# A change to a kernel

A Trainium2 kernel in Tile for eight cores. Each change is traced through the code before it is run; then its result is given, and at the end why.

## The inputs

From the reference program:

~~~python
kernel_name = 'mk_perceiver_d1_seqx_r4_9ce5fa'
~~~

The reference program's inputs, by name, type and shape, before any split over the cores:

~~~text
x: bfloat16 [2, 256, 256]
ctx_1024: bfloat16 [2, 4096, 256]
L0_xattn_Wq: bfloat16 [256, 1024]
L0_xattn_bq: bfloat16 [1024]
L0_xattn_Wk: bfloat16 [256, 1024]
L0_xattn_bk: bfloat16 [1024]
L0_xattn_Wv: bfloat16 [256, 1024]
L0_xattn_bv: bfloat16 [1024]
L0_xattn_Wo: bfloat16 [1024, 256]
L0_xattn_bo: bfloat16 [256]
L0_attn_W_q: bfloat16 [256, 256]
L0_attn_W_k: bfloat16 [256, 256]
L0_attn_W_v: bfloat16 [256, 256]
L0_attn_W_o: bfloat16 [256, 256]
L0_attn_W_down_kv: bfloat16 [256, 64]
L0_attn_W_up_k: bfloat16 [64, 256]
L0_attn_W_up_v: bfloat16 [64, 256]
L0_ffn_w_gate: bfloat16 [704, 256]
L0_ffn_w_up: bfloat16 [704, 256]
L0_ffn_w_down: bfloat16 [256, 704]
~~~

## The kernel

This version passes the check below. Lines that stand in the diff are not repeated here, as marked.

~~~python
import numpy as np
import concourse.bass as bass
from concourse import mybir
BF = mybir.dt.bfloat16
F32 = mybir.dt.float32
I32 = mybir.dt.int32
ACTF = mybir.ActivationFunctionType
ALU = mybir.AluOpType
AX = mybir.AxisListType
PE = mybir.EngineType.PE
ALL8 = [list(range(8))]
B = ("core_a",)
def input_shard_spec():
    four = ("core_b", "hbm")
    eight = ("core_a", "core_b", "hbm")
    return {
        "x": ("core_a", None, None),
        "ctx_1024": ("core_a", None, None),
        "L0_xattn_Wq": (None, four),
        "L0_xattn_Wk": (None, four),
        "L0_xattn_Wv": (None, four),
        "L0_xattn_bq": (four,),
        "L0_xattn_bk": (four,),
        "L0_xattn_bv": (four,),
        "L0_ffn_w_gate": (eight, None),
        "L0_ffn_w_up": (eight, None),
        "L0_ffn_w_down": (eight, None),
    }
def kernel(tc, ins, outs):
    nc = tc.nc
    x = ins["x"][0]
    ctx = ins["ctx_1024"][0]
    out = outs[0]
    pid_sp = nc.sync.partition_id()
    own_sp = (pid_sp & 3) * 64
    pid_v = nc.vector.partition_id()
    own_v = (pid_v & 3) * 64
    grp_v = nc.s_assert_within(pid_v & 4, 0, 4)
    t = np.arange(256, dtype=np.float32)
    dec = np.exp(-0.01 * np.abs(t[:, None] - t[None, :])).astype(np.float32) / 16.0
    dec = dec.reshape(2, 128, 4, 64).transpose(2, 1, 0, 3)
    dec_d = nc.inline_tensor(np.ascontiguousarray(dec.reshape(4 * 128, 128)), name="decay_tab")
    hm = (np.arange(128)[:, None] // 16 == np.arange(8)[None, :]).astype(np.float32)
    hm_d = nc.inline_tensor(np.ascontiguousarray(hm), name="headmask_tab")
    with (
        tc.sbuf_pool(name="sb", bufs=1) as sb,
        tc.sbuf_pool(name="wk", bufs=3) as wk,
        tc.psum_pool(name="psc", bufs=2) as psc,
        tc.psum_pool(name="ppj", bufs=1) as ppj,
        tc.psum_pool(name="pav", bufs=1) as pav,
# ... lines 51 to 82 stand in the diff
        nc.sync.dma_start(out=x_own[:], in_=x[bass.ds(own_sp, 64), :])
        dect = T([128, 2, 64], F32, "dect")
# ... lines 85 to 117 stand in the diff
            nc.vector.bn_stats(out=st[:n], in_=src)
# ... lines 119 to 213 stand in the diff
            with tc.collective(replica_groups=ALL8, shared_outs=[oTe[p][:]], sems=1) as cc:
                (recv,) = cc.sems
                inc = cc.remote_dma_broadcast_einops(oTe[p][:], oTm[p][:], remote_sem=recv, repeat="R p f -> S p R f")
                cc.wait_inc(recv, inc, acquire=[oTe[p][:]])
            nc.vector.tensor_copy(oT[:, :, p, :], oTe[p][:, bass.ds(grp_v, 4), :])
        def fp4(dst, src, n, nb, w, eng2, name):
            am = w.tile([128, nb], F32, name=name + "_am")
            sc = w.tile([128, nb], F32, name=name + "_sc")
            iv = w.tile([128, nb], F32, name=name + "_iv")
# ... lines 223 to 254 stand in the diff
                (recv,) = cc.sems
                inc = cc.remote_dma_broadcast_einops(wTe[:], wTm[:], remote_sem=recv, repeat="R p f -> S p R f")
                cc.wait_inc(recv, inc, acquire=[wTe[:]])
        kk = T([128, 2, 256], BF, "kk")
# ... lines 259 to 315 stand in the diff
        oT_own = T([128, 4, 2, 64], BF, "oT_own")
        for p in range(2):
            nc.vector.tensor_copy(oT_own[:, :, p, :], oT[:, :, p, bass.ds(own_v, 64)])
        xn1 = T([128, 2, 256], BF, "xn1")
# ... lines 320 to 332 stand in the diff
        xn1To = T([128, 2, 64], BF, "xn1To")
        nc.vector.tensor_copy(xn1To[:], xn1T[:, :, bass.ds(own_v, 64)])
        x1o = T([64, 256], F32, "x1o")
        p1o = psc.tile([64, 256], F32, name="ps_x1o", tag="sc")
        for n, (c, p) in enumerate(ks):
            nc.tensor.matmul(p1o[:], oT_own[:, c, p, :], wo[:, 2 * c + p, :], start=(n == 0), stop=(n == 7))
        nc.vector.tensor_tensor(x1o[:], p1o[:], xres_own[:], ALU.add)
        krT = T([128, 2, 256], BF, "krT")
        qb = T([128, 2, 8, 64], BF, "qb")
        pk = ppj.tile([128, 2, 256], F32, name="ps_kr", tag="pj")
        for m in range(2):
# ... lines 344 to 350 stand in the diff
        for m in range(2):
            nc.vector.tensor_tensor(qb[:, m], pq[:, m, :].unsqueeze(1).broadcast_to([128, 8, 64]),
                                    hmask[:].unsqueeze(2).broadcast_to([128, 8, 64]), ALU.mult)
        pv = ppj.tile([128, 2, 256], F32, name="ps_vr", tag="pj")
        for kt in range(2):
# ... lines 356 to 375 stand in the diff
        for e in range(2):
            r = slice(64 * e, 64 * e + 64)
            nc.vector.reciprocal(rc2[r], po2[r, :, 17 * e + 16 : 17 * e + 17])
            nc.vector.tensor_tensor(o2n[r], po2[r, :, 17 * e : 17 * e + 16], rc2[r].broadcast_to([64, 8, 16]), ALU.mult)
        pt2 = ppj.tile([128, 128], BF, name="ps_t2", tag="pj")
# ... lines 381 to 387 stand in the diff
        nc.vector.tensor_tensor(x2o[:], pw2[:], x1o[:], ALU.add)
# ... lines 389 to 395 stand in the diff
            nc.tensor.transpose(ptx[:, k, :], xqf[:, 128 * k : 128 * k + 128], ident[:64, :64])
        xqT = T([128, 2, 64], BF, "xqT")
        nc.vector.tensor_copy(xqT[:], ptx[:])
        pg = psc.tile([128, 2, 512], F32, name="ps_gu", tag="sc")
        for a in range(2):
            for k in range(2):
                for h in range(2):
                    nc.tensor.matmul(pg[64 * h : 64 * h + 64, a, 0:352].rearrange("p (r i) -> p r i", r=4), xqT[:, k, :],
                                     wTe[:, 4 * h : 4 * h + 4, (2 * a + k) * 88 : (2 * a + k) * 88 + 88],
                                     start=(k == 0), stop=(k == 1), skip_group_check=True)
        eg = T([128, 352], F32, "eg")
        nc.scalar.activation(eg[:], pg[:, 0, 0:352], ACTF.Exp, scale=-1.0)
        gs = T([128, 352], F32, "gs")
        nc.scalar.copy(gs[:], pg[:, 0, 0:352])
        nc.vector.tensor_scalar(eg[:], eg[:], 1.0, None, ALU.add)
        nc.vector.reciprocal(eg[:], eg[:])
        hh = T([128, 22, 16], F32, "hh")
        hf = hh[:].rearrange("p b s -> p (b s)")
# ... lines 414 to 420 stand in the diff
            sz = 128 if c < 2 else 96
            nc.tensor.transpose(pth[:sz, c, :], hqf[:, 128 * c : 128 * c + sz], ident[:])
# ... lines 423 to 429 stand in the diff
                             wTe[:sz, :, 352 + 32 * ch : 352 + 32 * ch + 32], start=(n == 0), stop=(n == 5))
        res = T([64, 256], BF, "res")
        nc.vector.tensor_tensor(res[:], pdn[:], x2o[:], ALU.add)
        fin = T([64, 8, 256], BF, "fin")
        with tc.collective(replica_groups=ALL8, shared_outs=[fin[:]], sems=1) as cc:
            (recv,) = cc.sems
            inc = cc.remote_dma_broadcast_einops(fin[:], res[:], remote_sem=recv, repeat="R p f -> S p R f")
            cc.wait_inc(recv, inc, acquire=[fin[:]])
        nc.sync.dma_start(out=out.rearrange("b (r p) e -> p (b r) e", p=64), in_=fin[:])
~~~

## The check

Each version is built for the chip and then run in the instruction-level simulator with its race detector on. The run must end, and the outputs must be finite and agree with the reference within bounds. A version can fail by a data race, a semaphore race, a deadlock, NaN or inf, wrong values, a read of memory that it has not written, or a refusal by the build. The simulator fills memory that was never written with NaN and refuses most reads of bytes that still belong to an earlier tile. Tile gives a tile its slot at its first write; tiles of one tag take their slots in the order in which the code first writes them, while other ready work may be reordered; a deadlock over slots is found when the kernel is built. The race detector takes semaphore waits and drains, with what follows from them, as order. Queue order serves between TensorE's matmuls and transposes, except in the row-tile case below; on another engine it does not order a compute instruction's write after an earlier compute instruction's read, whatever the distance. It also counts as data races, when nothing orders them, two engines on one PSUM bank and 32-partition quadrant, reads included; two matmuls from different row tiles of one tiling mode into one bank and quadrant; and two Pool instructions in which different Q7 cores both read or both write the same 16 partitions, the cores being counted from each operand's start partition. A wait on an engine's compute instruction covers its earlier compute instructions. Most reads of SBUF or PSUM bytes last written under another tensor's name are refused, padding included.

## Change 1, to the kernel above

~~~diff
--- before.py
+++ after.py
@@ -51,32 +51,49 @@
     ):
         def T(shape, dt, name):
             return sb.tile(shape, dt, name=name)
-        x_sb = T([128, 2, 256], BF, "x_sb")
-        nc.sync.dma_start(out=x_sb[:], in_=x.rearrange("(t p) e -> p t e", p=128))
-        wq = T([128, 2, 256], BF, "wq")
-        nc.scalar.dma_start(out=wq[:], in_=ins["L0_xattn_Wq"].rearrange("(k p) n -> p k n", p=128))
-        ctx_v = ctx.rearrange("(p t) e -> p t e", p=128)
-        cx = [T([128, 8, 256], BF, f"cx{i}") for i in range(4)]
-        nc.sync.dma_start(out=cx[0][:], in_=ctx_v[:, 0:8, :])
-        w_k = T([128, 4, 256], BF, "w_k")
-        w_v = T([128, 4, 256], BF, "w_v")
-        for h in range(2):
-            nc.scalar.dma_start(out=w_k[64 * h : 64 * h + 64], in_=ins["L0_xattn_Wk"].rearrange("(k p) n -> p k n", p=64))
-        for h in range(2):
-            nc.scalar.dma_start(out=w_v[64 * h : 64 * h + 64], in_=ins["L0_xattn_Wv"].rearrange("(k p) n -> p k n", p=64))
-        for i in range(1, 4):
-            nc.sync.dma_start(out=cx[i][:], in_=ctx_v[:, 8 * i : 8 * i + 8, :])
+        warm = T([128, 512], BF, "warm")
+        nc.vector.memset(warm[:], 0.0)
+        eps = T([128, 1], F32, "eps")
+        nc.vector.memset(eps[:], 1e-5)
+        ident = T([128, 128], BF, "ident")
+        nc.gpsimd.memset(ident[:], 1.0)
+        nc.gpsimd.affine_select(out=ident[:], in_=ident[:], pattern=[[-1, 128]], compare_op=ALU.is_equal, fill=0.0, base=0, channel_multiplier=1)
+        vext = T([128, 2, 32, 130], BF, "vext")
+        for e in range(2):
+            nc.gpsimd.memset(vext[:, :, :, 65 * e + 64 : 65 * e + 65], 1.0)
+        v2 = T([128, 2, 16, 17], BF, "v2")
+        nc.gpsimd.memset(v2[:, :, :, 16:17], 1.0)
+        def load_kp(name, src, eng):
+            tl = T([128, 2, 256], BF, name)
+            eng.dma_start(out=tl[:], in_=src.rearrange("(k p) n -> p k n", p=128))
+            return tl
+        x_sb = load_kp("x_sb", x, nc.scalar)
+        w_k = load_kp("w_k", ins["L0_xattn_Wk"], nc.scalar)
+        w_v = load_kp("w_v", ins["L0_xattn_Wv"], nc.scalar)
+        wq = load_kp("wq", ins["L0_xattn_Wq"], nc.scalar)
+        nc.scalar.preload_act_table_set("natural_log_exp_and_others")
+        cxT = [T([128, 2, 512], BF, f"cxT{i}") for i in range(8)]
+        for i in range(8):
+            nc.sync.dma_start_transpose(cxT[i][:], ctx[512 * i : 512 * i + 512, :])
         bq = T([128, 2], BF, "bq")
         bv = T([128, 2], BF, "bv")
         with nc.allow_non_contiguous_dma(reason="small"):
-            nc.scalar.dma_start(out=bq[:], in_=ins["L0_xattn_bq"].rearrange("(k p) -> p k", p=128))
-            nc.scalar.dma_start(out=bv[:], in_=ins["L0_xattn_bv"].rearrange("(k p) -> p k", p=128))
+            nc.gpsimd.dma_start(out=bq[:], in_=ins["L0_xattn_bq"].rearrange("(k p) -> p k", p=128))
+            nc.gpsimd.dma_start(out=bv[:], in_=ins["L0_xattn_bv"].rearrange("(k p) -> p k", p=128))
         wf = T([88, 3, 256], BF, "wf")
         nc.gpsimd.dma_start(out=wf[:, 0, :], in_=ins["L0_ffn_w_gate"][:, :])
         nc.gpsimd.dma_start(out=wf[:, 1, :], in_=ins["L0_ffn_w_up"][:, :])
         nc.gpsimd.dma_start(out=wf[:, 2, :], in_=ins["L0_ffn_w_down"][:, :].flatten().rearrange("(p f) -> p f", p=88))
+        ak = load_kp("ak", ins["L0_attn_W_k"], nc.sync)
+        av_ = load_kp("av_", ins["L0_attn_W_v"], nc.sync)
+        adn = T([128, 2, 64], BF, "adn")
+        nc.sync.dma_start(out=adn[:], in_=ins["L0_attn_W_down_kv"].rearrange("(k p) n -> p k n", p=128))
+        auk = T([64, 256], BF, "auk")
+        nc.sync.dma_start(out=auk[:], in_=ins["L0_attn_W_up_k"][:, :])
+        auv = T([64, 256], BF, "auv")
+        nc.sync.dma_start(out=auv[:], in_=ins["L0_attn_W_up_v"][:, :])
         wo = T([128, 8, 256], BF, "wo")
-        nc.scalar.dma_start(out=wo[:], in_=ins["L0_xattn_Wo"].rearrange("(k p) n -> p k n", p=128))
+        nc.sync.dma_start(out=wo[:], in_=ins["L0_xattn_Wo"].rearrange("(k p) n -> p k n", p=128))
         bo = T([128, 256], BF, "bo")
         nc.sync.dma_start(out=bo[:], in_=ins["L0_xattn_bo"][:].partition_broadcast(128))
         x_own = T([64, 256], BF, "x_own")
@@ -85,33 +102,19 @@
         nc.sync.dma_start(out=dect[:], in_=dec_d[bass.ds(own_sp * 2, 128), :].rearrange("p (t q) -> p t q", t=2))
         hmask = T([128, 8], F32, "hmask")
         nc.sync.dma_start(out=hmask[:], in_=hm_d[:, :])
-        def load_kp(name, src):
-            tl = T([128, 2, 256], BF, name)
-            nc.sync.dma_start(out=tl[:], in_=src.rearrange("(k p) n -> p k n", p=128))
-            return tl
-        aq = load_kp("aq", ins["L0_attn_W_q"])
-        ak = load_kp("ak", ins["L0_attn_W_k"])
-        av_ = load_kp("av_", ins["L0_attn_W_v"])
-        adn = T([128, 2, 64], BF, "adn")
-        nc.sync.dma_start(out=adn[:], in_=ins["L0_attn_W_down_kv"].rearrange("(k p) n -> p k n", p=128))
-        auk = T([64, 256], BF, "auk")
-        nc.sync.dma_start(out=auk[:], in_=ins["L0_attn_W_up_k"][:, :])
-        auv = T([64, 256], BF, "auv")
-        nc.sync.dma_start(out=auv[:], in_=ins["L0_attn_W_up_v"][:, :])
-        ao = T([128, 2, 256], BF, "ao")
-        for pr in range(8):
-            nc.gpsimd.dma_start(out=ao[16 * pr : 16 * pr + 16], in_=ins["L0_attn_W_o"][32 * pr : 32 * pr + 32, :].rearrange("(e d) n -> d e n", e=2))
-        ident = T([128, 128], BF, "ident")
-        nc.gpsimd.memset(ident[:], 1.0)
-        nc.gpsimd.affine_select(out=ident[:], in_=ident[:], pattern=[[-1, 128]], compare_op=ALU.is_equal, fill=0.0, base=0, channel_multiplier=1)
-        eps = T([128, 1], F32, "eps")
-        nc.vector.memset(eps[:], 1e-5)
-        vext = T([128, 2, 32, 130], BF, "vext")
-        for e in range(2):
-            nc.gpsimd.memset(vext[:, :, :, 65 * e + 64 : 65 * e + 65], 1.0)
-        v2 = T([128, 2, 16, 17], BF, "v2")
-        nc.gpsimd.memset(v2[:, :, :, 16:17], 1.0)
-        def layernorm_stats(src, n, name):
+        aq = load_kp("aq", ins["L0_attn_W_q"], nc.sync)
+        ao = load_kp("ao", ins["L0_attn_W_o"], nc.sync)
+        def stats2(src, name):
+            st = wk.tile([128, 2, 6], F32, name=name + "_st")
+            mv = wk.tile([128, 2, 2], F32, name=name + "_mv")
+            rs = wk.tile([128, 2], F32, name=name + "_rs")
+            for i in range(2):
+                nc.vector.bn_stats(out=st[:, i], in_=src(i))
+                nc.vector.bn_aggr(out=mv[:, i], in_=st[:, i])
+            nc.scalar.activation(rs[:], mv[:, :, 1], ACTF.Ln, bias=eps[:])
+            nc.scalar.activation(rs[:], rs[:], ACTF.Exp, scale=-0.5)
+            return mv, rs
+        def layernorm(dst, src, n, name):
             st = wk.tile([128, 6], F32, name=name + "_st")
             mv = wk.tile([128, 2], F32, name=name + "_mv")
             rs = wk.tile([128, 1], F32, name=name + "_rs")
@@ -119,95 +122,75 @@
             nc.vector.bn_aggr(out=mv[:n], in_=st[:n])
             nc.scalar.activation(rs[:n], mv[:n, 1:2], ACTF.Ln, bias=eps[:n])
             nc.scalar.activation(rs[:n], rs[:n], ACTF.Exp, scale=-0.5)
-            return mv, rs
-        def layernorm(dst, src, n, name):
-            mv, rs = layernorm_stats(src, n, name)
             nc.vector.tensor_scalar(dst, src, mv[:n, 0:1], rs[:n, 0:1], ALU.subtract, ALU.mult)
-        xn = T([128, 2, 256], BF, "xn")
-        for i in range(2):
-            layernorm(xn[:, i, :], x_sb[:, i, :], 128, f"ln1{i}")
-        xnT = T([128, 2, 256], BF, "xnT")
-        ps = psc.tile([128, 2, 256], BF, name="ps_xt", tag="sc")
-        for i in range(2):
-            for k in range(2):
-                nc.tensor.transpose(ps[:, k, 128 * i : 128 * i + 128], xn[:, i, 128 * k : 128 * k + 128], ident[:])
-        nc.vector.tensor_copy(xnT[:], ps[:])
-        bq8 = T([128, 2], F32, "bq8")
-        nc.vector.tensor_scalar(bq8[:], bq[:], 0.125, None, ALU.mult)
-        bvf = T([128, 2], F32, "bvf")
-        nc.vector.tensor_copy(bvf[:], bv[:])
-        qT = T([128, 2, 256], BF, "qT")
-        psq = psc.tile([128, 2, 256], F32, name="ps_q", tag="sc")
-        for p in range(2):
-            for k in range(2):
-                nc.tensor.matmul(psq[:, p, :], wq[:, k, 128 * p : 128 * p + 128], xnT[:, k, :], start=(k == 0), stop=(k == 1))
-        for p in range(2):
-            nc.scalar.activation(qT[:, p, :], psq[:, p, :], ACTF.Identity, bias=bq8[:, p : p + 1], scale=0.125)
-        cxT = T([128, 4, 16, 128], BF, "cxT")
-        kT = [T([128, 16, 2, 128], BF, f"kT{p}") for p in range(2)]
-        def transposes(i2):
-            pt = ppj.tile([128, 2, 4, 128], BF, name="ps_t", tag="pj")
-            for s in range(2):
-                for c in range(4):
-                    for e in range(2):
-                        kt = 4 * i2 + 2 * s + e
-                        nc.tensor.transpose(pt[64 * e : 64 * e + 64, s, c, :], cx[kt // 8][:, kt % 8, 64 * c : 64 * c + 64], ident[:])
-            nc.vector.tensor_copy(cxT[:, :, 2 * i2 : 2 * i2 + 2, :].rearrange("p c s k -> p s c k"), pt[:])
-        def kproj(p, j):
-            pt = ppj.tile([128, 2, 4, 128], F32, name="ps_k", tag="pj")
-            for c in range(4):
-                for e in range(2):
-                    r = slice(64 * e, 64 * e + 64)
-                    nc.tensor.matmul(pt[:, e], w_k[r, c, 128 * p : 128 * p + 128], cxT[r, c, 4 * j : 4 * j + 4, :], start=(c == 0), stop=(c == 3))
-            nc.vector.tensor_copy(kT[p][:, 4 * j : 4 * j + 4, :, :].rearrange("p s e k -> p e s k"), pt[:])
-        def vproj(p, j):
-            pt = ppj.tile([128, 2, 4, 128], F32, name="ps_v", tag="pj")
-            for s in range(4):
-                for c in range(4):
-                    for e in range(2):
-                        r = slice(64 * e, 64 * e + 64)
-                        nc.tensor.matmul(pt[:, e, s, :], cxT[r, c, 4 * j + s, :], w_v[r, c, 128 * p : 128 * p + 128], start=(c == 0), stop=(c == 3))
-            for e in range(2):
-                dst = vext[:, p, 8 * j + e : 8 * j + 8 : 2, :].rearrange("p s (h d) -> p s h d", h=2)[:, :, :, 0:64]
-                nc.vector.tensor_copy(dst, pt[:, e].rearrange("p s (h d) -> p s h d", h=2))
+        pj = ppj.tile([128, 2, 2, 256], F32, name="pj", tag="pj")
+        kT = [T([128, 32, 128], BF, f"kT{p}") for p in range(2)]
+        unit_no = [0]
+        def slot():
+            unit_no[0] += 1
+            return pj[:, :, unit_no[0] % 2, :]
+        def evac(eng, dst, src):
+            if eng is nc.scalar:
+                eng.copy(dst, src)
+            else:
+                eng.tensor_copy(dst, src)
+        R = [slice(0, 64), slice(64, 128)]
+        def kproj(p, i, eng=None):
+            pt = slot()
+            w = w_k[:, :, 128 * p : 128 * p + 128]
+            for sw in range(2):
+                for k in range(2):
+                    for r in range(2):
+                        b = r ^ sw
+                        nc.tensor.matmul(pt[:, b], w[R[r], k], cxT[i][R[r], k, 256 * b : 256 * b + 256],
+                                         start=(sw == 0 and k == 0), stop=(sw == 1 and k == 1), skip_group_check=True)
+            evac(eng or nc.vector, kT[p][:, 4 * i : 4 * i + 4, :].rearrange("p (b t) k -> p b (t k)", b=2), pt)
+        def vproj(p, i, eng=None):
+            pt = slot()
+            w = w_v[:, :, 128 * p : 128 * p + 128]
+            for t in range(2):
+                for sw in range(2):
+                    for k in range(2):
+                        for r in range(2):
+                            b = r ^ sw
+                            nc.tensor.matmul(pt[:, b, 128 * t : 128 * t + 128], cxT[i][R[r], k, 256 * b + 128 * t : 256 * b + 128 * t + 128], w[R[r], k],
+                                             start=(sw == 0 and k == 0), stop=(sw == 1 and k == 1), skip_group_check=True)
+            dst = vext[:, p, 4 * i : 4 * i + 4, :].rearrange("p s (h d) -> p s h d", h=2)[:, :, :, 0:64]
+            evac(eng or nc.vector, dst.rearrange("p (b t) h d -> p b t h d", b=2), pt.rearrange("p b (t h d) -> p b t h d", t=2, h=2))
         pex = {}
         def scores(p, s):
             pt = psc.tile([128, 2, 2, 256], F32, name="ps_s", tag="sc")
             for k in range(2):
                 for e in range(2):
-                    r = slice(64 * e, 64 * e + 64)
-                    nc.tensor.matmul(pt[:, e, k, :], kT[p][r, s, k, :], qT[r, p, :], start=True, stop=True)
-            ex = wk.tile([128, 2, 2, 256], BF, name="ex", tag="ex")
+                    nc.tensor.matmul(pt[:, e, k, :], kT[p][R[e], 2 * s + k, :], qT[R[e], p, :], start=True, stop=True)
+            ex = wk.tile([128, 2, 2, 256], BF, name="ex", tag="ex", bufs=4)
             nc.scalar.activation(ex[:], pt[:], ACTF.Exp)
             pex[(p, s)] = ex
         acc = {}
         def avmm(p, s):
             if s == 0:
-                acc[p] = [pav.tile([128, 2, 2, 65], F32, name=f"acc{r}", tag=f"acc{r}") for r in range(2)]
+                acc[p] = pav.tile([128, 2, 512], F32, name="acc", tag="acc")
             ex = pex.pop((p, s))
             for k in range(2):
                 for e in range(2):
-                    for qt in range(2):
+                    for sw in range(2):
                         for r in range(2):
-                            rr = slice(64 * r, 64 * r + 64)
-                            first = s == 0 and k == 0 and e == 0 and qt == 0
+                            qt = r ^ sw
+                            first = s == 0 and k == 0 and e == 0 and sw == 0
                             last = s == 15 and k == 1
-                            nc.tensor.matmul(acc[p][r][:, qt, e, :], ex[rr, e, k, 128 * qt : 128 * qt + 128],
-                                             vext[rr, p, 2 * s + k, 65 * e : 65 * e + 65], start=first, stop=last, skip_group_check=True)
+                            nc.tensor.matmul(acc[p][:, qt, 65 * e : 65 * e + 65], ex[R[r], e, k, 128 * qt : 128 * qt + 128],
+                                             vext[R[r], p, 2 * s + k, 65 * e : 65 * e + 65], start=first, stop=last, skip_group_check=True)
         oTm = [T([128, 256], BF, f"oTm{p}") for p in range(2)]
         def finish_pair(p):
-            s0 = wk.tile([128, 2, 2, 65], F32, name="os0")
-            s1 = wk.tile([128, 2, 2, 65], F32, name="os1")
             rec = wk.tile([128, 2, 2, 1], F32, name="orec")
             on = wk.tile([128, 2, 2, 64], BF, name="on")
-            nc.scalar.copy(s0[:], acc[p][0][:])
-            nc.vector.tensor_tensor(s1[:], s0[:], acc[p][1][:], ALU.add)
-            nc.vector.reciprocal(rec[:], s1[:, :, :, 64:65])
-            nc.vector.tensor_tensor(on[:], s1[:, :, :, 0:64], rec[:].broadcast_to([128, 2, 2, 64]), ALU.mult)
-            po = ppj.tile([128, 2, 128], BF, name="ps_o", tag="pj")
+            a = acc[p][:, :, 0:130].rearrange("p t (e d) -> p t e d", e=2)
+            nc.vector.reciprocal(rec[:], a[:, :, :, 64:65])
+            nc.vector.tensor_tensor(on[:], a[:, :, :, 0:64], rec[:].broadcast_to([128, 2, 2, 64]), ALU.mult)
+            po = pj[:, 0, p, 0:128].bitcast(BF).rearrange("p (t q) -> p t q", t=2)
             for qt in range(2):
                 nc.tensor.transpose(po[:, qt, :], on[:, qt].rearrange("p e d -> p (e d)"), ident[:])
-            nc.vector.tensor_scalar(oTm[p][:], po[:].rearrange("p t q -> p (t q)"), bvf[:, p : p + 1], None, ALU.add)
+            nc.vector.tensor_scalar(oTm[p][:], po.rearrange("p t q -> p (t q)"), bvf[:, p : p + 1], None, ALU.add)
         oTe = [T([128, 8, 256], BF, f"oTe{p}") for p in range(2)]
         oT = T([128, 4, 2, 256], BF, "oT")
         def exchange(p):
@@ -223,32 +206,40 @@
             xq = w.tile([128, nb, 16], F32, name=name + "_x")
             m = w.tile([128, nb, 16], F32, name=name + "_m")
             nc.vector.tensor_reduce(out=am[:n], in_=src, axis=AX.X, op=ALU.max, apply_absolute_value=True)
+            yield
             nc.vector.tensor_scalar(sc[:n], am[:n], 1.0 / 6.0, 1e-12, ALU.mult, ALU.max)
             nc.vector.reciprocal(iv[:n], sc[:n])
             nc.vector.tensor_scalar(iv[:n], iv[:n], 1.0 - 2.0**-22, None, ALU.mult)
             eng2.tensor_tensor(xq[:n], src, iv[:n].unsqueeze(2).broadcast_to([n, nb, 16]), ALU.mult)
+            yield
+            yield
+            yield
             nc.vector.tensor_scalar(m[:n].bitcast(I32), xq[:n].bitcast(I32), 0x7F800000, None, ALU.bitwise_and)
+            yield
             nc.vector.tensor_scalar(m[:n], m[:n], 1.0, 1.5 * 2.0**22, ALU.max, ALU.mult)
             eng2.tensor_tensor(xq[:n], xq[:n], m[:n], ALU.add)
             eng2.tensor_tensor(xq[:n], xq[:n], m[:n], ALU.subtract)
             eng2.tensor_tensor(dst, xq[:n], sc[:n].unsqueeze(2).broadcast_to([n, nb, 16]), ALU.mult)
+            yield
         wfq = T([88, 3, 256], BF, "wfq")
-        fp4(wfq[:].rearrange("p a (b s) -> p (a b) s", s=16), wf[:].rearrange("p a (b s) -> p (a b) s", s=16), 88, 48, sb, nc.gpsimd, "wq4")
         dn_d = nc.dram_tensor("dn_scratch", [88, 256], BF, kind="Internal")
-        nc.sync.dma_start(out=dn_d[:, :], in_=wfq[:, 2, :])
         wdq = T([32, 704], BF, "wdq")
-        nc.sync.dma_start(out=wdq[:], in_=dn_d[:, :].flatten().rearrange("(p f) -> p f", p=32))
         wTm = T([128, 544], BF, "wTm")
         nc.gpsimd.memset(wTm[:], 0.0)
         wTe = T([128, 8, 544], BF, "wTe")
         CH = [(0, 128), (128, 128), (352, 128), (480, 128), (256, 96), (608, 96)]
+        def quant_weights():
+            yield from fp4(wfq[:].rearrange("p a (b s) -> p (a b) s", s=16), wf[:].rearrange("p a (b s) -> p (a b) s", s=16), 88, 48, sb, nc.gpsimd, "wq4")
+            nc.sync.dma_start(out=dn_d[:, :], in_=wfq[:, 2, :])
+            nc.sync.dma_start(out=wdq[:], in_=dn_d[:, :].flatten().rearrange("(p f) -> p f", p=32))
         def ffn_weights():
-            pt = ppj.tile([128, 544], BF, name="ps_w", tag="pj")
+            pt = pj[:, 0].rearrange("p a b -> p (a b)").bitcast(BF)
             for a in range(2):
                 for k in range(2):
-                    nc.tensor.transpose(pt[:, (2 * a + k) * 88 : (2 * a + k) * 88 + 88], wfq[:, a, 128 * k : 128 * k + 128], ident[:88, :88])
-            for c, (st, sz) in enumerate(CH):
-                nc.tensor.transpose(pt[:sz, 352 + 32 * c : 352 + 32 * c + 32], wdq[:, st : st + sz], ident[:32, :32])
+                    c0 = (2 * a + k) * 88
+                    nc.tensor.transpose(pt[:, c0 : c0 + 88], wfq[:, a, 128 * k : 128 * k + 128], ident[:88, :88])
+            for n, (i0, sz) in enumerate(CH):
+                nc.tensor.transpose(pt[:sz, 352 + 32 * n : 384 + 32 * n], wdq[:, i0 : i0 + sz], ident[:32, :32])
             nc.vector.tensor_copy(wTm[:, 0:480], pt[:, 0:480])
             nc.vector.tensor_copy(wTm[0:96, 480:544], pt[0:96, 480:544])
             with tc.collective(replica_groups=ALL8, shared_outs=[wTe[:]], sems=1) as cc:
@@ -259,57 +250,78 @@
         vv = T([128, 2, 256], BF, "vv")
         def latent_weights():
             sT = sb.tile([128, 2, 256], BF, name="sT")
-            pt = ppj.tile([128, 2, 256], F32, name="ps_l", tag="pj")
+            pt = pj[:, 0]
             for j in range(2):
                 for i in range(2):
                     nc.tensor.matmul(pt[:, j, 128 * i : 128 * i + 128], ak[:, i, 128 * j : 128 * j + 128], ident[:], start=True, stop=False, skip_group_check=True)
                     nc.tensor.matmul(pt[:, j, 128 * i : 128 * i + 128], av_[:, i, 128 * j : 128 * j + 128], ident[:], start=False, stop=True, skip_group_check=True)
-            nc.vector.tensor_copy(sT[:], pt[:])
+            nc.vector.tensor_copy(sT[:], pt)
             aT = sb.tile([64, 256], BF, name="aT")
-            pt2 = ppj.tile([64, 256], F32, name="ps_l2", tag="pj")
+            pt2 = pj[0:64, 1, 0]
             for j in range(2):
-                nc.tensor.matmul(pt2[:], adn[:, j, :], sT[:, j, :], start=(j == 0), stop=(j == 1))
-            nc.vector.tensor_copy(aT[:], pt2[:])
-            for dst, up in ((kk, auk), (vv, auv)):
-                pt3 = ppj.tile([128, 2, 256], F32, name="ps_l3", tag="pj")
+                nc.tensor.matmul(pt2, adn[:, j, :], sT[:, j, :], start=(j == 0), stop=(j == 1))
+            nc.vector.tensor_copy(aT[:], pt2)
+            for n, (dst, up) in enumerate(((kk, auk), (vv, auv))):
+                pt3 = pj[:, n]
                 for i in range(2):
                     nc.tensor.matmul(pt3[:, i, :], aT[:, 128 * i : 128 * i + 128], up[:], start=True, stop=True)
-                nc.vector.tensor_copy(dst[:], pt3[:])
+                evac(nc.scalar if n else nc.vector, dst[:], pt3)
         xres = T([128, 2, 256], F32, "xres")
         xres_own = T([64, 256], F32, "xres_own")
-        for i in range(2):
-            nc.gpsimd.tensor_tensor(xres[:, i, :], x_sb[:, i, :], bo[:], ALU.add)
-        nc.gpsimd.tensor_tensor(xres_own[:], x_own[:], bo[:64], ALU.add)
+        xn = T([128, 2, 256], BF, "xn")
+        xnT = T([128, 2, 256], BF, "xnT")
+        bq8 = T([128, 2], F32, "bq8")
+        bvf = T([128, 2], F32, "bvf")
+        qT = T([128, 2, 256], BF, "qT")
+        units = [(f, p, i) for p in range(2) for i in range(8) for f in (kproj, vproj)]
+        def unit(n, eng=None):
+            if n < 32:
+                f, p, i = units[n]
+                f(p, i, eng)
         with tc.manual_schedule(engines={PE}):
-            transposes(0)
-            transposes(1)
-            kproj(0, 0)
-            vproj(0, 0)
-            for g in range(8):
-                p, j = divmod(g, 4)
-                for u in range(4):
-                    s = 4 * j + u
-                    scores(p, s)
-                    if g < 7:
-                        np_, nj = divmod(g + 1, 4)
-                        if u == 0 and g < 3:
-                            transposes(2 * nj)
-                        if u == 1:
-                            if g < 3:
-                                transposes(2 * nj + 1)
-                            kproj(np_, nj)
-                        if u == 2:
-                            vproj(np_, nj)
-                    if s > 0:
-                        avmm(p, s - 1)
-                    elif p > 0:
-                        avmm(p - 1, 15)
-                        finish_pair(p - 1)
-                        exchange(p - 1)
-                if g == 4:
+            wps = psc.tile([128, 512], F32, name="ps_warm", tag="sc")
+            for _ in range(8):
+                nc.tensor.matmul(wps[:], warm[:, 0:128], warm[:], start=True, stop=True)
+            mv, rs = stats2(lambda i: x_sb[:, i, :], "ln1")
+            for i in range(2):
+                nc.vector.tensor_scalar(xn[:, i, :], x_sb[:, i, :], mv[:, i, 0:1], rs[:, i : i + 1], ALU.subtract, ALU.mult)
+            unit(0, nc.scalar)
+            ps = psc.tile([128, 2, 256], BF, name="ps_xt", tag="sc")
+            for i in range(2):
+                for k in range(2):
+                    nc.tensor.transpose(ps[:, k, 128 * i : 128 * i + 128], xn[:, i, 128 * k : 128 * k + 128], ident[:])
+            nc.vector.tensor_copy(xnT[:], ps[:])
+            nc.vector.tensor_scalar(bq8[:], bq[:], 0.125, None, ALU.mult)
+            unit(1, nc.scalar)
+            psq = psc.tile([128, 2, 256], F32, name="ps_q", tag="sc")
+            for p in range(2):
+                for k in range(2):
+                    nc.tensor.matmul(psq[:, p, :], wq[:, k, 128 * p : 128 * p + 128], xnT[:, k, :], start=(k == 0), stop=(k == 1))
+            nc.scalar.activation(qT[:, 0, :], psq[:, 0, :], ACTF.Identity, bias=bq8[:, 0:1], scale=0.125)
+            nc.vector.tensor_scalar(qT[:, 1, :], psq[:, 1, :], 0.125, bq8[:, 1:2], ALU.mult, ALU.add)
+            unit(2)
+            unit(3)
+            nc.vector.tensor_copy(bvf[:], bv[:])
+            bg = quant_weights()
+            for n in range(32):
+                p, s = divmod(n, 16)
+                scores(p, s)
+                unit(n + 4)
+                if n:
+                    avmm(*divmod(n - 1, 16))
+                if n == 16:
+                    finish_pair(0)
+                    exchange(0)
+                if n >= 3:
+                    next(bg, None)
+                if n == 4:
+                    for i in range(2):
+                        nc.gpsimd.tensor_tensor(xres[:, i, :], x_sb[:, i, :], bo[:], ALU.add)
+                    nc.gpsimd.tensor_tensor(xres_own[:], x_own[:], bo[:64], ALU.add)
+                if n == 28:
+                    ffn_weights()
+                if n == 30:
                     latent_weights()
-                if g == 5:
-                    ffn_weights()
             avmm(1, 15)
             finish_pair(1)
             exchange(1)
@@ -320,13 +332,15 @@
         x1 = T([128, 2, 256], F32, "x1")
         xn1T = T([128, 2, 256], BF, "xn1T")
         ks = [(c, p) for p in range(2) for c in range(4)]
-        pst = ppj.tile([128, 2, 256], BF, name="ps_xt1", tag="pj")
+        pst = psc.tile([128, 2, 256], BF, name="ps_xt1", tag="sc")
+        p1 = [psc.tile([128, 256], F32, name=f"ps_x1{i}", tag="sc") if i else pav.tile([128, 256], F32, name="ps_x10", tag="acc") for i in range(2)]
         for i in range(2):
-            p1 = pav.tile([128, 256], F32, name=f"ps_x1{i}", tag=f"acc{i}")
             for n, (c, p) in enumerate(ks):
-                nc.tensor.matmul(p1[:], oT[:, c, p, 128 * i : 128 * i + 128], wo[:, 2 * c + p, :], start=(n == 0), stop=(n == 7))
-            nc.vector.tensor_tensor(x1[:, i, :], p1[:], xres[:, i, :], ALU.add)
-            layernorm(xn1[:, i, :], x1[:, i, :], 128, f"ln2{i}")
+                nc.tensor.matmul(p1[i][:], oT[:, c, p, 128 * i : 128 * i + 128], wo[:, 2 * c + p, :], start=(n == 0), stop=(n == 7))
+            nc.vector.tensor_tensor(x1[:, i, :], p1[i][:], xres[:, i, :], ALU.add)
+        mv, rs = stats2(lambda i: x1[:, i, :], "ln2")
+        for i in range(2):
+            nc.vector.tensor_scalar(xn1[:, i, :], x1[:, i, :], mv[:, i, 0:1], rs[:, i : i + 1], ALU.subtract, ALU.mult)
             for k in range(2):
                 nc.tensor.transpose(pst[:, k, 128 * i : 128 * i + 128], xn1[:, i, 128 * k : 128 * k + 128], ident[:])
         nc.vector.tensor_copy(xn1T[:], pst[:])
@@ -344,7 +358,7 @@
             for k in range(2):
                 nc.tensor.matmul(pk[:, m, :], kk[:, k, 128 * m : 128 * m + 128], xn1T[:, k, :], start=(k == 0), stop=(k == 1))
         nc.scalar.copy(krT[:], pk[:])
-        pq = pav.tile([128, 2, 64], F32, name="ps_q2", tag="acc0")
+        pq = pav.tile([128, 2, 64], F32, name="ps_q2", tag="acc")
         for m in range(2):
             for k in range(2):
                 nc.tensor.matmul(pq[:, m, :], aq[:, k, 128 * m : 128 * m + 128], xn1To[:, k, :], start=(k == 0), stop=(k == 1))
@@ -356,20 +370,18 @@
             for k in range(2):
                 nc.tensor.matmul(pv[:, kt, :], xn1T[:, k, 128 * kt : 128 * kt + 128], vv[:, k, :], start=(k == 0), stop=(k == 1))
         nc.scalar.copy(v2[:, :, :, 0:16], pv[:].rearrange("p t (h d) -> p t h d", h=16))
-        e2 = T([128, 2, 2, 8, 64], BF, "e2")
+        e2 = T([128, 2, 8, 2, 64], BF, "e2")
         for m in range(2):
             for kt in range(2):
                 pss = psc.tile([128, 8, 64], F32, name="ps_s2", tag="sc")
                 nc.tensor.matmul(pss[:].rearrange("p h q -> p (h q)"), krT[:, m, 128 * kt : 128 * kt + 128], qb[:, m].rearrange("p h q -> p (h q)"), start=True, stop=True)
                 sd = wk.tile([128, 8, 64], F32, name="sd")
                 nc.vector.tensor_tensor(sd[:], pss[:], dect[:, kt, :].unsqueeze(1).broadcast_to([128, 8, 64]), ALU.mult)
-                nc.scalar.activation(e2[:, m, kt], sd[:], ACTF.Exp)
-        po2 = pav.tile([128, 8, 34], F32, name="ps_o2", tag="acc1")
+                nc.scalar.activation(e2[:, kt, :, m, :], sd[:], ACTF.Exp)
+        po2 = pav.tile([128, 8, 34], F32, name="ps_o2", tag="acc")
         for pr in range(8):
-            m, hh = divmod(2 * pr, 8)
             for kt in range(2):
-                nc.tensor.matmul(po2[:, pr, :], e2[:, m, kt, hh : hh + 2, :].rearrange("p h q -> p (h q)"),
-                                 v2[:, kt, 2 * pr : 2 * pr + 2, :].rearrange("p h d -> p (h d)"),
+                nc.tensor.matmul(po2[:, pr, :], e2[:, kt, pr].rearrange("p m q -> p (m q)"), v2[:, kt, pr : 16 : 8, :],
                                  start=(kt == 0), stop=(kt == 1))
         o2n = T([128, 8, 16], BF, "o2n")
         rc2 = T([128, 8, 1], F32, "rc2")
@@ -381,7 +393,7 @@
         nc.tensor.transpose(pt2[:], o2n[:].rearrange("p a d -> p (a d)"), ident[:])
         o2T = T([128, 128], BF, "o2T")
         nc.vector.tensor_copy(o2T[:], pt2[:])
-        pw2 = pav.tile([64, 256], F32, name="ps_w2", tag="acc0")
+        pw2 = pav.tile([64, 256], F32, name="ps_w2", tag="acc")
         for e in range(2):
             nc.tensor.matmul(pw2[:], o2T[:, 64 * e : 64 * e + 64], ao[:, e, :], start=(e == 0), stop=(e == 1))
         x2o = T([64, 256], F32, "x2o")
@@ -389,7 +401,8 @@
         xn2 = T([64, 16, 16], F32, "xn2")
         layernorm(xn2[:].rearrange("p b s -> p (b s)"), x2o[:], 64, "ln3")
         xq = T([64, 16, 16], BF, "xq")
-        fp4(xq[:], xn2[:], 64, 16, sb, nc.vector, "xq4")
+        for _ in fp4(xq[:], xn2[:], 64, 16, sb, nc.vector, "xq4"):
+            pass
         ptx = ppj.tile([128, 2, 64], BF, name="ps_xq", tag="pj")
         xqf = xq[:].rearrange("p b s -> p (b s)")
         for k in range(2):
@@ -414,7 +427,8 @@
         nc.vector.tensor_tensor(eg[:], eg[:], gs[:], ALU.mult)
         nc.vector.tensor_tensor(hf, pg[:, 1, 0:352], eg[:], ALU.mult)
         hq = T([128, 22, 16], BF, "hq")
-        fp4(hq[:], hh[:], 128, 22, sb, nc.vector, "hq4")
+        for _ in fp4(hq[:], hh[:], 128, 22, sb, nc.vector, "hq4"):
+            pass
         hqf = hq[:].rearrange("p b s -> p (b s)")
         pth = ppj.tile([128, 3, 128], BF, name="ps_h", tag="pj")
         for c in range(3):
@@ -423,7 +437,7 @@
         hT = T([128, 3, 128], BF, "hT")
         nc.vector.tensor_copy(hT[:, 0:2], pth[:, 0:2])
         nc.scalar.copy(hT[:96, 2], pth[:96, 2])
-        pdn = pav.tile([64, 256], F32, name="ps_dn", tag="acc0")
+        pdn = pav.tile([64, 256], F32, name="ps_dn", tag="acc")
         order = [(0, 0, 0, 128), (1, 0, 1, 128), (2, 1, 0, 128), (3, 1, 1, 128), (4, 0, 2, 96), (5, 1, 2, 96)]
         for n, (ch, half, c, sz) in enumerate(order):
             nc.tensor.matmul(pdn[:].rearrange("p (r o) -> p r o", r=8), hT[:sz, c, 64 * half : 64 * half + 64],
~~~

### Trace

**1. The diff, hunk by hunk.**
- Loads: `cx` and the old `cxT` go. Eight `cxT{i}` [128,2,512] BF come from `dma_start_transpose` on sync. `w_k`, `w_v` become [128,2,256]. The memsets move up; `warm` and a table preload are new.
- `stats2` joins two layernorm statistics. `ao` is loaded with p=128.
- PSUM: one long-lived `pj` [128,2,2,256] F32 under tag `pj`; `slot()` alternates its inner index.
- `kproj`, `vproj` and `avmm` take row halves `R[r]` and a target `b = r ^ sw` or `qt = r ^ sw`. `acc` is one [128,2,512] F32 tile, tag `acc`, in place of `acc0` and `acc1`; `finish_pair` no longer adds two partial sums.
- `fp4` becomes a generator. `ffn_weights` and `latent_weights` use views of `pj`.
- The main loop is 32 trips with one `unit(n + 4)` each.
- Tail: `p1`, `pq`, `po2`, `pw2` and `pdn` change tags; `e2` is reordered to [128,2,8,2,64], and `v2` is read with step 8.

**2. PSUM space.** `psc`: the scores tile is 2·2·256·4 = 4096 B, 2 banks, times 2 buffers = 4. `pj` is 4096 B = 2 banks. `acc` is 2·512·4 = 4096 B = 2 banks. The sum is 8, exactly the bank count. `pg` in `sc` also needs 2 banks per slot. Space closes.

**3. Slots.** Is there a slot cycle? In `sc` the first writes run `ps_warm`, `ps_xt`, `ps_q`, then the scores. `ps_warm` has no reader and ends with its eight matmuls. `ps_q` takes the third place, after `ps_warm`. `acc` for p=1 is first written by `avmm(1, 0)` at n=17, after `finish_pair(0)` at n=16. `ps_kr` needs `pj` back; its last use is `finish_pair(1)`, before `ps_kr` in the code. In the tail `ps_x10` takes `acc` after `finish_pair(1)`, and the `sc` tiles `ps_x11`, `ps_xt1`, `ps_x1o` each follow readers that do not depend on them. No cycle appears.

**4. `ex` lifetime.** At trip n, `scores` makes `ex` n before `avmm` pops n−1, so two are live; `bufs=4` covers that.

**5. Unwritten reads.** `kproj(p, i)` reads `cxT[i]`, written by the transpose DMA under that name. Units 0 to 3 fill kT0 and vext for i=0 and 1, covering tiles 0 to 7. Trip n=0 reads kT0 tiles 0 and 1. Unit 30 is (kproj, 1, 7) and runs at n=26; `scores(1, 14)`, reading tile 28, is at n=30. `vext` ones at columns 64 and 129 come from the gpsimd memsets. `wTm` is memset before the two copies. `ident` is written before its first transpose. `quant_weights` has 6 yields, all consumed from n=3, so it ends by n=9, long before n=28. Every read here has an earlier writer.

**6. Accumulate bits in `kproj`.** For b=0 the first matmul is sw=0, k=0, r=0 with start; b=1 gets r=1 with start. Each bank then takes k=1 from the same r, and k=0, 1 from the other r at sw=1: four terms per bank, covering 256 rows of the contraction. A start clears the whole bank's bits, the other slot's half included, but that group has already finished, and bits are cleared rather than data. `vproj` t=1 starts after t=0 stops in the same bank. Numerically this is sound.

**7. Bits in `avmm`.** `first` holds only for s=0, k=0, e=0, sw=0: r=0 starts bank qt=0, r=1 starts bank qt=1. Columns 65 to 129 (e=1) later find clear bits and overwrite. The values are sound if the matmuls land one after another.

**8. Do the matmuls land so?** The contraction uses 64 rows, `w[R[r], k]`, with `R = [slice(0, 64), slice(64, 128)]`. Operands starting at partition 0 or 64 sit in row tile 0 or row tile 64 of one tiling mode. The output spans all 128 partitions, all four quadrants. `pt[:, b]` begins b·512 fp32 = b·2048 B into `pj`, so b is the bank. For `unit(0)`, slot 1, the sequence of (row tile → bank) is:

| sw | k | r=0 | r=1 |
|---|---|---|---|
| 0 | 0 | 0 → bank 0 | 64 → bank 1 |
| 0 | 1 | 0 → bank 0 | 64 → bank 1 |
| 1 | 0 | 0 → bank 1 | 64 → bank 0 |
| 1 | 1 | 0 → bank 1 | 64 → bank 0 |

Neighbours within one sw use different banks. At the swap, the fourth matmul is row tile 64 into bank 1 and the fifth is row tile 0 into bank 1, at the same columns. The sixth, row tile 64 into bank 0, likewise follows the third, row tile 0 into bank 0.

**9. Is there an order between the fourth and fifth?** The Trainium skill's page "PSUM — Partial Sum Buffer" says that different row tiles may not access one bank at the same time, that software must synchronise them, and that 4 or more columns raise the collision error. Here there are 256 columns. The page "TensorE: Matmul & The Clock Gate" says that matmuls in distinct row groups run concurrently, starting about 4 ns apart, though starts and ends stay in program order. That in-order completion does not keep the writes apart in time. Tile gives these two TensorE instructions queue order only, and the check does not accept queue order across row tiles of one tiling mode that write one bank and quadrant. `manual_schedule(engines={PE})` fixes the issue order and adds no wait. No evacuation lies between sw=0 and sw=1: `evac` follows all eight matmuls. The pair is unordered.

**10. What the old code did.** `kproj` wrote `pt[:, e]` from row half e only, one bank per row tile. `avmm` wrote `acc[p][r]` from row half r only, and `finish_pair` added the two. The separation is what the diff removes.

**11. The same in `vproj` and `avmm`.** `vproj` meets it at each sw swap and again from t=0 to t=1. In `avmm`, s=0, k=0, e=0: sw=0 gives r=1 → qt=1, then sw=1 gives r=0 → qt=1, adjacent, and this repeats across 16 s. `scores` keeps bank e for `R[e]` and is clean.

**12. Remaining places.** DVE reads of `pj` beside PE writes to the other half of the bank: Tile serialises two engines on one bank of a tensor. `finish_pair` reads PSUM `a` with SBUF `rec`, one PSUM tensor input. All transposing DMAs are on sync, one stream. In `po2` the head pair becomes (pr, pr+8): `e2[:, kt, pr]` carries m=0, 1 and `v2[:, kt, pr : 16 : 8, :]` carries the same heads, and `ao` in `(k p)` order places half e at rows 128e + 16pr + d, consistent. There the output [128, 34] meets a moving operand [128, 2, 17]: 34 elements each, but with differing dims; the Trainium skill does not say whether a builder rejects that, so it stays a residual risk.

**13. Weighing.** The cross-row-tile overlap in one bank is present from `unit(0)` on every schedule, because the PE order is fixed. A build refusal over `po2` would come earlier, but no line supports it. The forecast is a data race, first reported in the first `kproj` between row tiles 0 and 64 on one bank of `pj`.

Verdict before the run: it fails with a data race (chance of passing: 7 in 100).

### Result

The version failed with a data race.

~~~text
concourse.bass_interp.WorkerRaceCondition: Worker process crashed during simulation: 1 (exit code 1), 2 (exit code 1), 3 (exit code 1), 4 (exit code 1), 5 (exit code 1), 6 (exit code 1), 7 (exit code 1), 8 (exit code 1)
Worker 1 raised bass_rust.PsumBankConflict: PSUM bank conflict (core 0): PE WRITE(pj_182) and the earlier PE WRITE(pj_182) both use PSUM bank 5, partitions 0-31, and nothing orders them: the earlier instruction is PE instruction #24 and engine PE is only synchronized with PE instructions through #0. PSUM collision: two Tensor Engine matmuls from different row tiles (stationary operands at SBUF partitions 64 and 0, tiling mode 64x128) write the same PSUM bank quadrant (partitions 0-127 and 0-127) without ordering. The PE array runs different row tiles of one tiling mode concurrently; on trn2 th [cut]
Prior Instruction I-229 :  PE Matmult out=[dt.float32@pj_182_set+768:[[1024, 128], [1, 256]]] in=[dt.bfloat16@cxT0_134_set+66304:[[1024, 64], [1, 256]], dt.bfloat16@w_k_127_set+33024:[[512, 64], [1, 128]]] start_tensor_calc=False stop_tensor_calc=False tile_size=(64, 128) tile_position=(64, 0) ldweights=False  layer=timed_kernel
Current Instruction I-230 :  PE Matmult out=[dt.float32@pj_182_set+768:[[1024, 128], [1, 256]]] in=[dt.bfloat16@cxT0_134_set+256:[[1024, 64], [1, 256]], dt.bfloat16@w_k_127_set:[[512, 64], [1, 128]]] start_tensor_calc=False stop_tensor_calc=False tile_size=(64, 128) tile_position=(0, 0) ldweights=False  layer=timed_kernel
Prior Instruction Traceback:
File "kernel.py", line 288, in kernel
unit(0, nc.scalar)
File "kernel.py", line 280, in unit
f(p, i, eng)
File "kernel.py", line 145, in kproj
nc.tensor.matmul(pt[:, b], w[R[r], k], cxT[i][R[r], k, 256 * b : 256 * b + 256],
~~~

## Trying a fix

Steps 8 and 9 found it. I-229 is the fourth `kproj` matmul, row tile (64, 0), `pj_182_set+768`. I-230 is the fifth, tile (0, 0), same offset, bank 5. Step 11's `vproj` and `avmm` need the same cure: one 128-row tile per product. The message is cut.

~~~diff
--- before.py
+++ after.py
@@ -139,10 +139,8 @@
             pt = slot()
             w = w_k[:, :, 128 * p : 128 * p + 128]
-            for sw in range(2):
+            for b in range(2):
                 for k in range(2):
-                    for r in range(2):
-                        b = r ^ sw
-                        nc.tensor.matmul(pt[:, b], w[R[r], k], cxT[i][R[r], k, 256 * b : 256 * b + 256],
-                                         start=(sw == 0 and k == 0), stop=(sw == 1 and k == 1), skip_group_check=True)
+                    nc.tensor.matmul(pt[:, b], w[:, k], cxT[i][:, k, 256 * b : 256 * b + 256],
+                                     start=(k == 0), stop=(k == 1), skip_group_check=True)
             evac(eng or nc.vector, kT[p][:, 4 * i : 4 * i + 4, :].rearrange("p (b t) k -> p b (t k)", b=2), pt)
         def vproj(p, i, eng=None):
@@ -150,10 +148,8 @@
             w = w_v[:, :, 128 * p : 128 * p + 128]
             for t in range(2):
-                for sw in range(2):
+                for b in range(2):
                     for k in range(2):
-                        for r in range(2):
-                            b = r ^ sw
-                            nc.tensor.matmul(pt[:, b, 128 * t : 128 * t + 128], cxT[i][R[r], k, 256 * b + 128 * t : 256 * b + 128 * t + 128], w[R[r], k],
-                                             start=(sw == 0 and k == 0), stop=(sw == 1 and k == 1), skip_group_check=True)
+                        nc.tensor.matmul(pt[:, b, 128 * t : 128 * t + 128], cxT[i][:, k, 256 * b + 128 * t : 256 * b + 128 * t + 128], w[:, k],
+                                         start=(k == 0), stop=(k == 1), skip_group_check=True)
             dst = vext[:, p, 4 * i : 4 * i + 4, :].rearrange("p s (h d) -> p s h d", h=2)[:, :, :, 0:64]
             evac(eng or nc.vector, dst.rearrange("p (b t) h d -> p b t h d", b=2), pt.rearrange("p b (t h d) -> p b t h d", t=2, h=2))
@@ -174,11 +170,9 @@
             for k in range(2):
                 for e in range(2):
-                    for sw in range(2):
-                        for r in range(2):
-                            qt = r ^ sw
-                            first = s == 0 and k == 0 and e == 0 and sw == 0
-                            last = s == 15 and k == 1
-                            nc.tensor.matmul(acc[p][:, qt, 65 * e : 65 * e + 65], ex[R[r], e, k, 128 * qt : 128 * qt + 128],
-                                             vext[R[r], p, 2 * s + k, 65 * e : 65 * e + 65], start=first, stop=last, skip_group_check=True)
+                    for qt in range(2):
+                        first = s == 0 and k == 0 and e == 0
+                        last = s == 15 and k == 1
+                        nc.tensor.matmul(acc[p][:, qt, 65 * e : 65 * e + 65], ex[:, e, k, 128 * qt : 128 * qt + 128],
+                                         vext[:, p, 2 * s + k, 65 * e : 65 * e + 65], start=first, stop=last, skip_group_check=True)
         oTm = [T([128, 256], BF, f"oTm{p}") for p in range(2)]
         def finish_pair(p):
~~~

All accumulating products now use one full row tile, so queue order serves. Each `kproj` bank gets two terms of 128 rows, the same 256-row sum; `avmm` starts each of its two banks once. `scores` keeps one bank per half. No PSUM space is added. The remaining risk is a second fault hidden behind the early stop: the layout from `dma_start_transpose`, the reused views of `pj`, or the reordered tail. The build already accepted those shapes and slots. Chance of passing: 85 in 100.

The patched version passed the check.

The pass confirms the forecast: no race is left and the values agree. The message's fault is cured by design, since each product of `kproj`, `vproj` and `avmm` reads all 128 rows in one row tile; no wait is added. Given up is the running of two row halves side by side in `kproj`, `vproj` and `avmm`. In `avmm` a bank per half, summed in `finish_pair`, would also serve. No hunk was tested alone, and nothing ran on a chip.

## Why change 1 failed

The rule is in the stated check and the PSUM page: two row tiles of one tiling mode may not write one bank and quadrant at once, and software must order them. Before the change each row half had a bank of its own, and for `avmm` `finish_pair` added the two. A chip would be harmed: the page measured error 1004 at 4 or more fp32 columns per matmul for such pairs, and these have 256.

The trace in hindsight. Steps 8 and 9 decided it.

Step 8 is loose in one detail: "`pt[:, b]` begins b·512 fp32" into `pj` leaves out the slot. In slot 1, which `unit(0)` uses, it begins 256 fp32 later, at 768 for b=1. The bank is still b, so the verdict stands.

Recounted: 4 + 2 + 2 banks make 8; six yields are reached at n=3 to 8, and n=9 ends the generator.

The patched version leaves the `po2` matmul as it was and passes, so the build doubt of steps 12 and 13 closes. The races of step 11 in `vproj` and `avmm` were never reported by a run, because the first one in `kproj` ended it; the patch removes all three together.

To carry over. When a change splits a matmul's contraction into row tiles, tabulate row tile against PSUM bank and quadrant for each matmul, and look for a bank and quadrant that two row tiles of one tiling mode write with no wait between.
